# A change to a kernel

A Trainium2 kernel in raw Bass. Each change is traced through the code before it is run; then its result is given, and at the end why.

## The inputs

From the reference program:

~~~python
kernel_name = 'mk_seq_preln_d2_jaxref_r8_53b847'
~~~

The reference program's inputs, by name, type and shape:

~~~text
L0_attn_x: float32 [4, 1024, 128]
L0_attn_W_kv: float32 [128, 32]
L0_attn_g_kv: float32 [32]
L0_attn_W_kdec: float32 [32, 128]
L0_attn_W_vdec: float32 [32, 128]
L0_attn_W_q: float32 [128, 64]
L0_attn_W_qdec: float32 [64, 128]
L0_attn_W_krope: float32 [128, 512]
L0_attn_W_qrope: float32 [64, 512]
L0_attn_W_o: float32 [128, 128]
L0_ffn_router_w: float32 [128, 8]
L0_ffn_router_b: float32 [8]
L0_ffn_w1: float32 [8, 128, 1024]
L0_ffn_w2: float32 [8, 512, 128]
L1_attn_Wqkv: float32 [384, 128]
L1_attn_bqkv: float32 [384]
L1_attn_Wout: float32 [128, 128]
L1_attn_bout: float32 [128]
L1_attn_Wgate: float32 [128, 128]
L1_attn_bgate: float32 [128]
L1_attn_pos_bias: float32 [38, 16]
L1_ffn_ln_gamma: float32 [128]
L1_ffn_ln_beta: float32 [128]
L1_ffn_abel_w: float32 [128, 128]
L1_ffn_abel_b: float32 [128]
L1_ffn_moe_gate_w: float32 [128, 8]
L1_ffn_moe_gate_b: float32 [8]
L1_ffn_ew1: float32 [8, 128, 256]
L1_ffn_eb1: float32 [8, 256]
L1_ffn_ew2: float32 [8, 256, 128]
L1_ffn_eb2: float32 [8, 128]
L1_ffn_gens: float32 [3, 128, 128]
L1_ffn_gc_w: float32 [256, 1]
L1_ffn_gc_b: float32 [1]
~~~

## The kernel

This version passes the check below. Parts that the changes do not touch are left out, as marked.

~~~python
import numpy as np
import concourse.bass as bass
from concourse import mybir
from collections import namedtuple
from contextlib import ExitStack
F32 = mybir.dt.float32
F32R = mybir.dt.float32r
BF16 = mybir.dt.bfloat16
U32 = mybir.dt.uint32
ALU = mybir.AluOpType
ACT = mybir.ActivationFunctionType
AX = mybir.AxisListType
B, T, D = 4, 1024, 128
NT = B * T // 128
OFFS = sorted(set(range(33)) | {48, 64, 96, 128, 192})
NEG = -1.0e30
SCALE0 = float(1.0 / np.sqrt(np.float32(40.0)))
SCALE1 = float(8 ** -0.5)
FAR = (48, 64, 96, 128, 192)
WAY = 192
NE = NT + 7
FULL0 = -(-((B - 1) * T - 8 * 127) // 128)
class Lane:
    def __init__(self, eng, own):
        self.eng, self.own, self.n, self.met, self.stage = eng, own, 0, {}, 0
    def wait_ge(self, sem, n):
        n += sem.base
        if n > self.met.get(sem.h.name, 0):
            self.met[sem.h.name] = n
            self.eng.wait_ge(sem.h, n)
    def then(self, ins):
        self.n += 1
        ins.then_inc(self.own.h, 1)
        self.wait_ge(self.own, self.n)
# ... lines 35 to 37 left out
    def __init__(self, slots):
        self.slots, self.log, self.count, self.items = slots, {r: [] for r in slots}, {}, []
    def add(self, kind, *at, ring=None):
        n = self.count[kind] = self.count.get(kind, 0) + 1
        slot = before = None
        if ring:
            log, size = self.log[ring], self.slots[ring]
            slot, before = len(log) % size, log[-size] if len(log) >= size else None
            log.append((kind, n))
        w = Work(kind, n, at, slot, before)
        self.items.append(w)
        return w
# ... lines 50 to 58 left out
            except StopIteration:
                alive = False
    for _ in side:
        pass
def all_of(*parts):
    for part in parts:
        for _ in part:
            pass
class Program:
    def __init__(self, nc, ctx, a, out):
        self.nc, self.ctx, self.a, self.out = nc, ctx, a, out
        self.sems = {}
        self.full, self.read = {}, {}
        self.S = [ctx.enter_context(nc.psum_tensor(f"S{i}", [128, 1024], F32)) for i in range(3)]
        self.A = [ctx.enter_context(nc.psum_tensor(f"A{i}", [128, 512], F32)) for i in range(2)]
        self.order = Order({"S": 3, "A": 2, "C": 1, "P": 1, "L": 1, "V": 1, "X": 2})
        self.C, self.P, self.L, self.V = self.S[0], self.S[1], self.A[0], self.A[1]
        self.X = [self.S[2][:, 512 * i:512 * i + 512] for i in range(2)]
        self.x = self.sb(ctx, "x", [128, NT, D])
        self.big = self.sb(ctx, "big", [128, 12288])
        self.low = self.sb(ctx, "low", [128, 2048])
        self.mid = self.sb(ctx, "mid", [128, 2048])
        self.ident = self.sb(ctx, "ident", [128, 128])
        self.stats = self.sb(ctx, "stats", [128, 8, 6])
        self.mv = self.sb(ctx, "mv", [128, 8, 2])
        self.rs = self.sb(ctx, "rs", [128, 8])
        self.half = self.sb(ctx, "half", [128, 8])
        self.barriers = 0
    def sem(self, name):
        if name not in self.sems:
            self.sems[name] = Signal(self.ctx.enter_context(self.nc.semaphore(name)), 0)
        return self.sems[name]
    def again(self, name, old, value):
        self.sems[name] = Signal(self.sem(old).h, self.sem(old).base + value)
    def follow(self, kind, old):
        n = self.order.count[old] * (2 if old in BY_HALF else 1)
        self.again("pe_" + kind, "pe_" + old, n)
        self.again("rd_" + kind, "rd_" + old, n)
    def made(self, kind):
        return self.sem("pe_" + kind)
    def done(self, kind):
        return self.sem("rd_" + kind)
    def sb(self, st, name, shape, dt=F32):
        return st.enter_context(self.nc.sbuf_tensor(name, shape, dt))
def within(room, at, *shape, dt=F32):
    n = int(np.prod(shape))
    part = room[:, at:at + n]
    if dt != F32:
        part = part.bitcast(dt)
    names = "abcd"[:len(shape)]
    sizes = {c: m for c, m in zip(names[1:], shape[1:])}
    return part.rearrange(f"p ({' '.join(names)}) -> p {' '.join(names)}", **sizes) if len(shape) > 1 else part
def ln_stats(p, dve, ve, src, n):
    for i in range(n):
        ins = ve.bn_stats(p.stats[:, i, :], src[:, i, :])
    dve.then(ins)
def ln_mean(p, dve, ve, n):
    for i in range(n):
        ins = ve.bn_aggr(p.mv[:, i, :], p.stats[:, i, :])
    ins.then_inc(p.sem("v_mean").h, 1)
def ln_rstd(p, pool, ge, w, eps, n):
    pool.wait_ge(p.sem("v_mean"), w.n)
    pool.then(ge.tensor_scalar(p.rs[:, 0:n], p.mv[:, 0:n, 1], eps, 1.0, ALU.add, ALU.mult))
    ge.tensor_tensor(p.rs[:, 0:n], p.rs[:, 0:n], p.half[:, 0:n], ALU.pow).then_inc(p.sem("g_rstd").h, 1)
def ln_apply(p, ve, dst, src, some):
    for i in some:
        ins = ve.tensor_scalar(dst[:, i, :], src[:, i, :], p.mv[:, i, 0:1], p.rs[:, i:i + 1], ALU.subtract, ALU.mult)
    return ins
BY_HALF = ("mx", "st", "rope")
def free_half(p, lane, w, h):
    if w.before:
        kind, n = w.before
        lane.wait_ge(p.done(kind), 2 * n - 1 + h if kind in BY_HALF else n)
def free_slot(p, lane, w):
    if w.before:
        free_half(p, lane, w, 1)
def turn_over(te, p, dst, src, n):
    for i in range(n):
        ins = te.transpose(dst[:, 128 * i:128 * i + 128], src[:, i, :], p.ident[:])
    return ins
CAP, RW0 = B * T + 128, 132
class Route0:
    loads = ("rw", "iota", "rb", "tri", "one", "base", "first", "idn")
    def __init__(self, p, st):
        def sb(name, shape, dt=F32):
            return p.sb(st, name, shape, dt)
        self.xs = p.nc.dram_tensor("xs", (8 * CAP + 128, RW0), F32, kind="Internal").ap()
        self.small = {n: sb(n + "0", [128, w]) for n, w in
                      (("rw", 8), ("iota", 8), ("rb", 8), ("tri", 128), ("one", 128), ("base", 8), ("first", 8), ("idn", NT))}
        self.lg, self.m8, self.d8, self.ex, self.oh, self.pa = (sb(n, [128, 4, 8]) for n in ("lg0", "m80", "d80", "ex0", "oh0", "pa0"))
        self.hot = sb("hot0", [128, 32], BF16)
        self.tri, self.one = sb("tri16", [128, 128], BF16), sb("one16", [128, 128], BF16)
        self.i8, self.fi, self.sm, self.posf = sb("i80", [128, 4, 8], U32), sb("fi0", [128, 4]), sb("sm0", [128, 4]), sb("posf0", [128, 4])
        self.posu, self.share = [sb(f"posu0{q}", [128, 4], U32) for q in range(3)], sb("share", [128, 32])
        self.xr, self.xT = [], []
        self.n, self.slot = {}, {}
    def more_room(self, p, st):
        for q in (1, 2):
            self.xr.append(p.sb(st, f"xr{q}", [128, 4, RW0]))
            self.xT.append(p.sb(st, f"xrT{q}", [128, 512]))
    def pieces(self, o, b, h):
        o.add("ln1", b, h)
        yield
        self.n[b, h] = o.add("ln2", b, h).n
        yield
        o.add("rn", b, h)
        yield
        o.add("rT", b, h, ring="S")
        yield
        self.slot["rl", b, h] = o.add("rl", b, h, ring="S").slot
        yield
        o.add("rhot", b, h)
        yield
        self.slot["rk", b, h] = o.add("rk", b, h, ring="S").slot
        o.add("rpos", b, h)
        yield
        for i in range(4):
            o.add("send0", b, h, i)
            yield
def room0(w):
    return max(0, 2 * (w.at[0] - B + 1) + w.at[1] + 1) if w.at[0] == B - 1 else 0
def route0_tensor(p, r, pe, te, w):
    s, S, m, q = w.slot, p.S, r.small, room0(w)
    if w.kind == "rT":
        pe.wait_ge(p.sem("v_xr"), w.n)
        turn_over(te, p, S[s], r.xr[q][:, :, 0:128], 4).then_inc(p.made("rT").h, 1)
    elif w.kind == "rl":
        pe.wait_ge(p.sem("d_r0"), 16 * len(r.loads))
        pe.wait_ge(p.done("rT"), w.n)
        for i in range(4):
            ins = te.matmul(S[s][:, 8 * i:8 * i + 8], r.xT[q][:, 128 * i:128 * i + 128], m["rw"][:], start=True, stop=True)
        ins.then_inc(p.made("rl").h, 1)
    elif w.kind == "rk":
        pe.wait_ge(p.sem("v_hot"), w.n)
# ... lines 193 to 195 left out
        for i in range(4):
            ins = te.matmul(S[s][:, 64:72], r.one[:], r.hot[:, 8 * i:8 * i + 8], start=(i == 0), stop=(i == 3))
        ins.then_inc(p.made("rk").h, 1)
def route0_scalar(p, r, act, se, w):
    if w.kind == "rT":
        act.wait_ge(p.made("rT"), w.n)
        if not room0(w):
            act.wait_ge(p.made("wo"), 2 * (w.at[0] + 1))
            if w.n > 1:
                act.wait_ge(p.made("rl"), w.n - 1)
        se.activation(r.xT[room0(w)][:], p.S[w.slot][:, 0:512], ACT.Copy).then_inc(p.done("rT").h, 1)
    elif w.kind == "rhot":
        act.wait_ge(p.sem("v_negmax"), w.n)
        se.activation(r.ex[:], r.d8[:], ACT.Exp).then_inc(p.sem("a_ex").h, 1)
def route0_vector(p, r, dve, ve, w):
    S, s, m, q = p.S, w.slot, r.small, room0(w)
# ... lines 212 to 222 left out
    elif w.kind == "rl":
        dve.wait_ge(p.made("rl"), w.n)
        ve.tensor_tensor(r.lg[:], S[s][:, 0:32].rearrange("p (n e) -> p n e", e=8),
                         m["rb"][:, None, :].broadcast_to([128, 4, 8]), ALU.add).then_inc(p.done("rl").h, 1)
        dve.wait_ge(p.done("rl"), w.n)
        for i in range(4):
            ins = ve.max(r.m8[:, i, :], r.lg[:, i, :])
# ... lines 230 to 239 left out
            ve.tensor_copy(r.one[:], m["one"][:])
        ve.tensor_copy(r.hot[:], r.oh[:].rearrange("p n e -> p (n e)")).then_inc(p.sem("v_hot").h, 1)
    elif w.kind == "rpos":
        s = r.slot["rk", w.at[0], w.at[1]]
        dve.wait_ge(p.made("rk"), w.n)
        dve.then(ve.tensor_tensor(r.pa[:], S[s][:, 0:32].rearrange("p (n e) -> p n e", e=8), m["base"][:, None, :].broadcast_to([128, 4, 8]), ALU.add))
        ve.tensor_tensor(m["base"][:], m["base"][:], S[s][:, 64:72], ALU.add).then_inc(p.done("rk").h, 1)
        dve.then(ve.tensor_tensor(r.pa[:], r.pa[:], r.oh[:], ALU.mult))
        dve.then(ve.tensor_reduce(r.posf[:], r.pa[:], AX.X, ALU.add))
# ... lines 249 to 252 left out
def route0_gpsimd(p, r, pool, ge, w):
    if w.kind == "send0":
        q, i = room0(w), w.at[2]
        half = 2 * w.at[0] + w.at[1]
        pool.wait_ge(p.sem("v_pos0"), half + 1)
        pool.wait_ge(p.sem("v_xr"), half + 1)
        ge.indirect_dma_start(r.xs, bass.IndirectOffsetOnAxis(r.posu[q][:, i:i + 1], 0), r.xr[q][:, i, :], None).then_inc(p.sem("d_sc3" if q else "d_sc0").h, 16)
LAG = 4
NP0 = 6
NU = 8 * B
EARLY = 3
NEXT = {(3, 0): ("ln1",), (3, 2): ("ln2",), (3, 5): ("ln3",), (3, 6): ("ln4",), (3, 8): ("xnT",), (3, 10): ("kv",),
        (4, 0): ("kv2",), (4, 3): ("kv3",), (4, 4): ("kvT",), (4, 6): ("v",), (4, 10): ("cq",), (5, 2): ("ck",)}
TURNS = {}
for n, (name, i) in enumerate((("cq", 0), ("cq", 1), ("ck", 0), ("ck", 1))):
    for later, kind in enumerate(("rope", "spin", "high", "low")):
        at = 8 + 4 * n + later
        TURNS.setdefault((at // 12, at % 12), []).append((kind, name, i))
ROUTES = [((2, 3), (2, 4), (2, 6), (2, 8), (2, 10), (3, 0), (3, 2), (3, 4), (3, 5), (3, 6), (3, 7)),
          ((6, 4), (6, 5), (6, 7), (6, 9), (6, 11), (7, 1), (7, 3), (7, 4), (7, 5), (7, 6), (7, 7))]
class Attn0:
    names = ("wkd", "wvd", "wo0")
    def __init__(self, p, st, route):
        self.route = route
        def sb(name, shape, dt=F32):
            return p.sb(st, name, shape, dt)
# ... lines 279 to 286 left out
        self.xnT = within(p.mid, 0, T)
        self.kvs, self.kvT = sb("kvs", [128, 8, 32]), within(p.mid, T, T)
        self.CH = {n: within(p.big, 2 * T * i, 2, T, dt=F32R) for i, n in enumerate(("cq", "ck"))}
        self.RH = {n: within(p.big, 4 * T + 4 * T * i, 2, 2, T, dt=F32R) for i, n in enumerate(("cq", "ck"))}
        self.Q = [sb(f"Qp{i}", [128, 2, T], F32R) for i in range(4)]
        self.K = [sb(f"Kp{i}", [128, 2, T], F32R) for i in range(4)]
        self.V = [sb(f"V{i}", [128, 8, 16, 9]) for i in range(2)]
        self.P = [sb(f"P{i}", [128, 2, 512]) for i in range(NP0)]
        self.mx, self.first, self.mT = sb("mx", [128, 2, 8]), sb("first", [128, 2, 4]), sb("mT", [16, 128], F32R)
        self.oT, self.rec = sb("oT", [128, 512]), sb("rec", [128, 8, 2])
        self.at, self.aT = sb("at", [128, 8, 128]), sb("aT", [128, 512])
        route.xr.append(self.tB[:].rearrange("p h d -> p (h d)")[:, 0:4 * RW0].rearrange("p (n w) -> p n w", w=RW0))
        route.xT.append(self.aT)
        self.ln = {}
        self.items = self.order(p.order)
    def order(self, o):
        start = len(o.items)
        pend, tails = [], []
        routes = {(b, h): self.route.pieces(o, b, h) for b in range(B - 1) for h in range(2)}
        def maxima(u, i):
            if i == 0 and u > 0:
                o.add("mxT", u - 1, ring="S")
            if u < NU:
                o.add("mx", u, *pieces[i], ring="S")
        pieces = [(qt, part) for qt in range(7, -1, -1) for part in range(qt // 4 + 1)]
        def flush():
            two = (pend.pop(0), pend.pop(0))
            u, qh, kb = two[1].at[:3]
            o.add("pv", u, qh, two)
            if kb == 7:
                tails.append(tail(u))
        def tail(u):
            o.add("ao", u)
            yield
            o.add("oT", u, ring="S")
            if u % 8 == 7:
                for k in range(2):
                    yield
                    o.add("aT", u // 8, k, ring="S")
                    yield
                    o.add("wo", u // 8, k, ring="S")
        def attend(u):
            for qh in range(2):
                for kb in range(4 * qh + 4):
                    pend.append(o.add("st", u, qh, kb, max(0, 128 * (kb - 4 * qh)), ring="S"))
                    if len(pend) == LAG:
                        flush()
                    if tails and next(tails[0], 0) == 0:
                        tails.pop(0)
                    yield
        def beside(u, step):
            b, n = u // 8 + 1, u // 4 + 1
            for h in range(2):
                if u >= 8 and (u % 8, step) in ROUTES[h]:
                    next(routes[b - 2, h])
            if b < B:
                for kind in NEXT.get((u % 8, step), ()):
                    o.add(kind, b, ring="S" if kind in ("xnT", "kv", "kvT", "v", "cq", "ck") else None)
            if n < 2 * B:
                for kind, name, i in TURNS.get((u % 4, step), ()):
                    o.add(kind, n // 2, n % 2, name, i, ring="S" if kind == "rope" else None)
        def first(*kinds):
            for kind in kinds:
                if isinstance(kind, tuple):
                    o.add(kind[0], 0, 0, *kind[1:], ring="S" if kind[0] == "rope" else None)
                else:
                    o.add(kind, 0, ring="S" if kind in ("fuse", "xnT", "kv", "kvT", "v", "cq", "ck") else None)
        first("fuse", "ln1", "ln2", "ln3", "ln4", "xnT", ("rope", "cq", 0), ("spin", "cq", 0), ("high", "cq", 0), "kv", ("rope", "cq", 1),
              ("spin", "cq", 1), ("high", "cq", 1), ("low", "cq", 0), "kv2", "cq", ("low", "cq", 1), ("rope", "ck", 0), ("spin", "ck", 0),
              ("high", "ck", 0), "kv3", "kvT", ("rope", "ck", 1), ("spin", "ck", 1), ("high", "ck", 1), ("low", "ck", 0), "ck",
              ("low", "ck", 1), "v")
        for i in range(12 + EARLY):
            maxima(i // 12, i % 12)
        for u in range(NU):
            for step, _ in enumerate(attend(u)):
                i = 12 * (u + 1) + step + EARLY
                if i // 12 <= NU:
                    maxima(i // 12, i % 12)
                beside(u, step)
                if (u, step) == (NU - 1, 10):
                    o.add("tiles0", 0)
        while pend:
# ... lines 369 to 371 left out
def shipped(p, lane, u, *names):
    for name in names:
        lane.wait_ge(p.sem(f"d_{name[1]}{u % 4}"), 128 * (u // 4 + 1))
def blocks(w, pair):
    first = w.at[3] // 128
    some = [n for n in ((0, 3), (1, 2))[pair] if n >= first]
    return some, 2 - len(some)
def diagonal(w):
    u, qh, kb = w.at[:3]
    return 8 * u + kb + 1 if kb >= 4 * qh else 0
def rope_room(k, w):
    return (k.P[4], k.P[5]) if w.n in (2, 4) else (k.tA, k.tB)
def ship(k, u, name, high, dst, h):
    r, q = 16 * (2 * u % 8 + h), 8 * (2 * u % 16 + h)
    rope, content = k.RH[name][r:r + 16].bitcast(F32), k.CH[name][q:q + 8].bitcast(F32)
    for at, many, src in ((64, 2, rope[:, high]), (96, 1, content[:, high:high + 1]), (104, 2, content),
                          (0, 4, rope.rearrange("p a b t -> p (a b) t"))):
        yield dst[at:at + many * src.shape[0], h, :].bitcast(F32), src
def attn0_sync(p, k, f0, sp, ye):
# ... lines 391 to 400 left out
    for u in range(NU):
# ... lines 402 to 404 left out
        for name, tiles, high in (("cq", k.Q, 0), ("ck", k.K, 1)):
            dst = tiles[u % 4]
            if group:
                sp.wait_ge(p.sem("g_rope_l"), 4 * group - (2 if name == "cq" else 0))
            else:
                sp.wait_ge(p.sem("v_rope_l"), 2 if name == "cq" else 4)
            sp.wait_ge(p.done(name), b + 1)
            for h in range(1 if u == 1 or (u == 0 and name == "ck") else 2):
# ... lines 413 to 430 left out
def attn0_tensor(p, k, pe, te):
    S, A, W = p.S, p.A, k.W
    for w in k.items:
        s = w.slot
        if w.kind not in BY_HALF:
            free_slot(p, pe, w)
        if w.kind in ("rT", "rl", "rk"):
            route0_tensor(p, k.route, pe, te, w)
        if w.kind == "xnT":
            pe.wait_ge(p.sem("d_id"), 16)
            pe.wait_ge(p.sem("v_xn"), w.n)
            turn_over(te, p, S[s], k.xn, 8).then_inc(p.made("xnT").h, 1)
        elif w.kind == "fuse":
            pe.wait_ge(p.sem("d_wf"), 16 * 3)
            te.matmul(S[s][:, 0:512], k.wqT[:], k.P[0][0:64, 0, :], start=True, stop=True)
            te.matmul(S[s][:, 512:640], k.wqT[:], k.P[2][0:64, 0, 0:128], start=True, stop=True).then_inc(p.made("fuse").h, 1)
        elif w.kind == "kv":
            pe.wait_ge(p.done("xnT"), w.n)
            pe.wait_ge(p.sem("d_w"), WEIGHTS0)
            for i in range(8):
                ins = te.matmul(S[s][:, 32 * i:32 * i + 32], k.xnT[:, 128 * i:128 * i + 128], k.wkv[:], start=True, stop=True)
            ins.then_inc(p.made("kv").h, 1)
        elif w.kind == "kvT":
            pe.wait_ge(p.sem("v_kvn"), w.n)
            turn_over(te, p, S[s][0:32, :], k.kvs, 8).then_inc(p.made("kvT").h, 1)
        elif w.kind in ("cq", "ck"):
            if w.kind == "cq":
                pe.wait_ge(p.done("xnT"), w.n)
                pe.wait_ge(p.done("fuse"), 1)
            else:
                pe.wait_ge(p.done("kvT"), w.n)
                pe.wait_ge(p.sem("v_weights"), 1)
            weight, src = (k.wqd, k.xnT) if w.kind == "cq" else (W["wkd"], k.kvT)
# ... lines 464 to 467 left out
        elif w.kind == "v":
            pe.wait_ge(p.done("kvT"), w.n)
            pe.wait_ge(p.sem("v_weights"), 1)
            for i in range(8):
# ... lines 472 to 474 left out
        elif w.kind == "rope":
            b, g, name, i = w.at
            c = slice(512 * i, 512 * i + 512)
            pe.wait_ge(p.done("xnT"), b + 1)
            pe.wait_ge(p.done("fuse"), 1)
            pe.wait_ge(p.sem("d_c"), CONSTS0)
            for e in range(2):
                m = 256 * g + 128 * e
                free_half(p, pe, w, e)
                te.matmul(S[s][:, 512 * e:512 * e + 512], k.R[name][:, m:m + 128], k.xnT[:, c], start=True, stop=True).then_inc(p.made("rope").h, 1)
        elif w.kind == "mx":
            u, qt, part = w.at
            Q, K, n = k.Q[u % 4], k.K[u % 4], min(512, 128 * (qt + 1) - 512 * part)
            pe.wait_ge(p.sem("g_ones"), 1)
            shipped(p, pe, u, "cq", "ck")
            for h in range(2):
                free_half(p, pe, w, h)
                te.matmul(S[s][:, 512 * h:512 * h + n], Q[0:120, h, 128 * qt:128 * qt + 128],
                          K[0:120, h, 512 * part:512 * part + n], start=True, stop=True).then_inc(p.made("mx").h, 1)
        elif w.kind == "mxT":
            pe.wait_ge(p.done("mx"), 24 * w.n)
            te.transpose(S[s][0:16, 0:128], k.mx[:].rearrange("p h n -> p (h n)"), p.ident[:]).then_inc(p.made("mxT").h, 1)
        elif w.kind == "st":
            u, qh, kb, c = w.at
            Q, K = k.Q[u % 4], k.K[u % 4]
            pe.wait_ge(p.sem(f"d_m{u % 2}"), 16 * (u // 2 + 1))
            for h in range(2):
                free_half(p, pe, w, h)
                te.matmul(S[s][:, 512 * h + c:512 * h + 512], K[0:121, h, 128 * kb:128 * kb + 128],
                          Q[0:121, h, 512 * qh + c:512 * qh + 512], start=True, stop=True).then_inc(p.made("st").h, 1)
        elif w.kind == "pv":
            u, qh, two = w.at
            pe.wait_ge(p.done("v"), u // 8 + 1)
            pe.wait_ge(p.sem("v_zero"), 2)
            if u > 1:
                pe.wait_ge(p.done("ao"), u - 1)
            pe.wait_ge(p.done("st"), 2 * two[1].n)
            if diagonal(two[1]):
                pe.wait_ge(p.sem("g_causal"), diagonal(two[1]))
            for e in two:
                kb = e.at[2]
                for pair in range(2):
                    reached, skipped = blocks(e, pair)
                    for h in range(2 if reached else 0):
# ... lines 519 to 523 left out
        elif w.kind == "oT":
            pe.wait_ge(p.done("ao"), w.n)
            for i in range(4):
                ins = te.transpose(S[s][:, 128 * i:128 * i + 128], k.oT[:, 128 * i:128 * i + 128], p.ident[:])
            ins.then_inc(p.made("oT").h, 1)
        elif w.kind == "aT":
            b, half = w.at
            pe.wait_ge(p.done("oT"), 8 * (b + 1))
            for i, n in enumerate((0, 1, 3, 2)):
                ins = te.transpose(S[s][:, 128 * i:128 * i + 128], k.at[:, 4 * half + n, :], p.ident[:])
            ins.then_inc(p.made("aT").h, 1)
        elif w.kind == "wo":
            pe.wait_ge(p.done("aT"), w.n)
            pe.wait_ge(p.sem("d_w"), WEIGHTS0)
            for i in range(4):
                c = slice(128 * i, 128 * i + 128)
                ins = te.matmul(S[s][:, c], k.aT[:, c], W["wo0"][:], start=True, stop=True)
            ins.then_inc(p.made("wo").h, 1)
def attn0_scalar(p, k, act, se):
    S, a = p.S, p.a
# ... lines 544 to 548 left out
    for w in k.items:
        s = w.slot
        if w.kind in ("rT", "rhot"):
            route0_scalar(p, k.route, act, se, w)
        if w.kind == "xnT":
            act.wait_ge(p.made("xnT"), w.n)
            if w.n > 1:
                act.wait_ge(p.made("rope"), 16 * (w.n - 1))
            se.activation(k.xnT, S[s][:], ACT.Copy).then_inc(p.done("xnT").h, 1)
        elif w.kind == "fuse":
            act.wait_ge(p.made("fuse"), 1)
            se.activation(k.R["cq"][:], S[s][:, 0:512], ACT.Copy)
            se.activation(k.wqd[:], S[s][:, 512:640], ACT.Copy).then_inc(p.done("fuse").h, 1)
        elif w.kind == "high":
            b, g, name, i = w.at
            act.wait_ge(p.sem("v_spin"), w.n)
            if 2 * b + g:
                for u in range(8 * b + 4 * g - 4, 8 * b + 4 * g):
                    shipped(p, act, u, name)
            se.activation(k.RH[name][:, 0 if name == "cq" else 1, :, 512 * i:512 * i + 512], rope_room(k, w)[0][:], ACT.Copy).then_inc(p.sem("a_rope").h, 1)
        elif w.kind == "kv":
            act.wait_ge(p.made("kv"), w.n)
            if w.n > 1:
                act.wait_ge(p.made("kvT"), w.n - 1)
            kv = S[s][:, 0:256].rearrange("p (n d) -> p n d", d=32)
            se.activation(k.kvs[:], kv, ACT.Copy).then_inc(p.done("kv").h, 1)
        elif w.kind == "kvT":
            act.wait_ge(p.made("kvT"), w.n)
            act.wait_ge(p.sem("g_kvT0"), 1)
            if w.n > 1:
                act.wait_ge(p.made("ck"), w.n - 1)
            se.activation(k.kvT[0:32, :], S[s][0:32, :], ACT.Copy).then_inc(p.done("kvT").h, 1)
        elif w.kind in ("cq", "ck"):
            act.wait_ge(p.made(w.kind), w.n)
            if w.n > 1:
                for u in range(8 * w.n - 12, 8 * w.n - 8):
                    shipped(p, act, u, w.kind)
            se.activation(k.CH[w.kind][:, 0 if w.kind == "cq" else 1, :], S[s][:], ACT.Copy).then_inc(p.sem("a_high").h, 1)
        elif w.kind == "v":
            act.wait_ge(p.made("v"), w.n)
            act.wait_ge(p.sem("g_ones"), 1)
            if w.n > 2:
                act.wait_ge(p.made("pv"), 48 * (w.n - 2))
            se.activation(k.V[(w.n - 1) % 2][:, :, :, 0:8], S[s][:].rearrange("p (n h d) -> p n h d", n=8, h=16),
                          ACT.Copy).then_inc(p.done("v").h, 1)
            if w.n == 1:
                act.wait_ge(p.sem("v_rope_l"), 4)
                act.wait_ge(p.done("ck"), 1)
                for u, name, tiles, high in ((0, "ck", k.K, 1), (1, "cq", k.Q, 0), (1, "ck", k.K, 1)):
                    for rows, src in ship(k, u, name, high, tiles[u % 4], 1):
                        se.dma_start(rows, src).then_inc(p.sem(f"d_{name[1]}{u % 4}").h, 16)
        elif w.kind == "st":
            c = w.at[3]
            if w.n > NP0:
                act.wait_ge(p.made("pv"), (w.n - NP0 + 1) // 2)
            for h in range(2):
                act.wait_ge(p.made("st"), 2 * w.n - 1 + h)
                se.activation(k.P[(w.n - 1) % NP0][:, h, c:512], S[s][:, 512 * h + c:512 * h + 512], ACT.Exp, scale=SCALE0).then_inc(p.done("st").h, 1)
        elif w.kind == "ao":
            u = w.at[0]
            act.wait_ge(p.made("pv"), 6 * u + 6)
            if w.n > 1:
                act.wait_ge(p.made("oT"), w.n - 1)
            se.activation(k.oT[:], p.A[u % 2][:], ACT.Copy).then_inc(p.done("ao").h, 1)
        elif w.kind == "aT":
            act.wait_ge(p.made("aT"), w.n)
            if w.n > 1:
                act.wait_ge(p.made("wo"), w.n - 1)
            if w.at[0] > 0 and w.at[1] == 0:
                act.wait_ge(p.made("rl"), 2 * w.at[0])
            se.activation(k.aT[:], S[s][:, 0:512], ACT.Copy).then_inc(p.done("aT").h, 1)
def attn0_vector(p, k, f0, dve, ve):
    S, x = p.S, p.x
    ve.memset(k.later[:, 0:384], 0.0)
    for A in p.A:
        ve.memset(A[:], 0.0).then_inc(p.sem("v_zero").h, 1)
    for w in k.items:
        s = w.slot
        if w.kind in ("rn", "rl", "rhot", "rpos"):
            route0_vector(p, k.route, dve, ve, w)
        elif w.kind == "ln1" and len(w.at) == 2:
            b, h = w.at
            dve.wait_ge(p.done("wo"), 2 * b + h + 1)
            dve.wait_ge(p.sem("v_mean"), k.route.n[b, h] - 1)
            ln_stats(p, dve, ve, x[:, 8 * b + 4 * h:8 * b + 4 * h + 4, :], 4)
# ... lines 634 to 654 left out
        elif w.kind == "tiles0":
            dve.wait_ge(p.sem("d_f0"), 16 * len(f0.loads))
            dve.wait_ge(p.made("rope"), 16 * B)
            dve.wait_ge(p.made("v"), B)
            dve.wait_ge(p.done("rk"), 2 * (B - 1))
            tiles0(p, dve, ve, f0, 0)
        elif w.kind == "kv2":
            dve.wait_ge(p.done("kv"), w.n)
            if w.n == 1:
                dve.wait_ge(p.sem("v_spin"), 2)
# ... lines 665 to 674 left out
        elif w.kind in ("cq", "ck"):
            dve.wait_ge(p.sem("a_high"), 2 * w.n - (w.kind == "cq"))
            if w.n > 1:
                for u in range(8 * w.n - 12, 8 * w.n - 8):
# ... lines 679 to 682 left out
        elif w.kind == "rope":
            c = slice(512 * w.at[3], 512 * w.at[3] + 512)
            dve.wait_ge(p.made("rope"), 2 * w.n - 1)
            dve.wait_ge(p.sem("d_c"), CONSTS0)
            if w.n > 5:
# ... lines 688 to 696 left out
            for e in range(2):
                dve.wait_ge(p.made("rope"), 2 * w.n - 1 + e)
                ve.tensor_tensor(tA[:, e, :], S[s][:, 512 * e:512 * e + 512], k.cos[:, c], ALU.mult)
                ve.tensor_tensor(tB[:, e, :], S[s][:, 512 * e:512 * e + 512], k.sin[:, c], ALU.mult).then_inc(p.done("rope").h, 1)
        elif w.kind == "spin":
            tA, tB = rope_room(k, w)
            dve.wait_ge(p.done("rope"), 2 * w.n)
            ve.tensor_tensor(tA[:, 0, :], tA[:, 0, :], tB[:, 1, :], ALU.subtract)
            ve.tensor_tensor(tA[:, 1, :], tA[:, 1, :], tB[:, 0, :], ALU.add).then_inc(p.sem("v_spin").h, 1)
# ... lines 706 to 719 left out
                    ve.tensor_reduce(k.first[:, h, qt - 4:qt - 3], S[s][:, 512 * h:512 * h + 512], AX.X, ALU.max).then_inc(p.done("mx").h, 1)
# ... lines 721 to 733 left out
            ve.tensor_scalar(k.mT[:], S[s][0:16, 0:128], -1.0, None, ALU.mult).then_inc(p.done("mxT").h, 1)
        elif w.kind == "oT":
            u = w.at[0]
            r = u % 8
            o = S[s][:, 0:512].rearrange("p (n h d) -> p n h d", n=8, h=2)
            dve.wait_ge(p.made("oT"), w.n)
            dve.then(ve.reciprocal(k.rec[:, :, :, None], o[:, :, :, 8:9]))
            if u >= 8:
                dve.wait_ge(p.made("aT"), 2 * (u // 8))
            ve.tensor_tensor(k.at[:, :, 16 * r:16 * r + 16].rearrange("p n (h d) -> p n h d", h=2), o[:, :, :, 0:8],
                             k.rec[:, :, :, None].broadcast_to([128, 8, 2, 8]), ALU.mult).then_inc(p.done("oT").h, 1)
        elif w.kind == "wo":
            b, half = w.at
            xb = x[:, 8 * b + 4 * half:8 * b + 4 * half + 4, :].rearrange("p n d -> p (n d)")
            dve.wait_ge(p.made("wo"), w.n)
            ve.tensor_tensor(xb, xb, S[s][:, 0:512], ALU.add).then_inc(p.done("wo").h, 1)
def attn0_gpsimd(p, k, pool, ge):
    pool.then(ge.memset(p.half[:], -0.5))
    ge.memset(k.kvT, 0.0).then_inc(p.sem("g_kvT0").h, 1)
    for V in k.V:
        pool.then(ge.memset(V[:, :, :, 8:9], 1.0))
# ... lines 755 to 757 left out
    for w in k.items:
# ... lines 759 to 772 left out
        elif w.kind == "mxT":
            u = w.at[0]
            pool.wait_ge(p.done("mxT"), w.n)
            ge.dma_start(k.Q[u % 4][120:121, :, :].rearrange("p h (n d) -> p (h n) d", d=128).bitcast(F32),
                         k.mT[:].bitcast(F32)[:, None, :]).then_inc(p.sem(f"d_m{u % 2}").h, 16)
        elif w.kind == "st" and diagonal(w):
            u, qh, kb, c = w.at
            P = k.P[(w.n - 1) % NP0]
# ... lines 781 to 783 left out
def barrier(p, lane, eng):
    lane.stage += 1
    if lane.own:
        eng.drain().then_inc(p.sem("stage").h, 1)
    lane.wait_ge(p.sem("stage"), 4 * lane.stage)
SQ, DEG = 10, 9
NX, NH, NW, ND = 6, 4, 3, 5
DD = 3
EXP_AHEAD = 3
class Ahead1:
    def __init__(self, p, st):
        def sb(name, shape, dt=F32):
            return p.sb(st, name, shape, dt)
        self.wt = {n: sb(n, [128, 128]) for n in ("uq", "uk", "uv", "uw", "ug", "uo", "bo")}
        self.bias, self.ms, self.bq = sb("bias1", [128, 4]), sb("ms", [128, 5]), sb("bq", [128, 5])
        self.near, self.far = sb("near", [128, 2, 1024]), sb("far", [128, 3, 80])
        self.blk = sb("blk", [128, 16])
        self.yg = sb("yg", [128, 8, 128])
class Ffn0:
    loads = ("thr", "upto", "tix", "t128", "pads")
    def __init__(self, p, st, route):
        def sb(name, shape, dt=F32):
            return p.sb(st, name, shape, dt)
        self.route = route
        self.ys = p.nc.dram_tensor("ys", (B * T, 128), F32, kind="Internal").ap()
# ... lines 809 to 818 left out
        self.cnt, self.nt, self.left, self.cs, self.jump, self.upto17, self.done, self.done128 = (within(p.mid, at, 8) for at in rest)
# ... lines 820 to 830 left out
        self.hh = [sb(f"hh{i}", [128, 512]) for i in range(NH)]
        self.yo = [sb(f"yo{i}", [128, 128]) for i in range(4)]
        self.items = self.order(p.order)
    def order(self, o):
        start = len(o.items)
        def exponentials():
            o.add("gT", ring="S")
            for d in range(DEG - 1, 0, -1):
                o.add("ex", d, ring="S")
                yield
            o.add("fT", ring="S")
            for n in range(SQ):
                o.add("sq", n, ring="S")
                yield
            o.add("R", ring="S")
        one, two = (self.route.pieces(o, B - 1, h) for h in range(2))
        beside = {0: (one, two), 1: (one, two), 2: (one, two), 3: (one,), 4: (one, two), 5: (one, two), 6: (one, one, one, two),
                  7: (two, two, two, two)}
        for half in (one, one, two):
            next(half)
        steps = exponentials()
        for t in range(NE + DD):
            if t < NE:
                o.add("turn", t, ring="A")
                o.add("chose", t)
            for i in range(t + (t > 0), min(t + 2, NE)):
                o.add("pick", i)
            if 0 <= t - 1 < NE:
                o.add("up", t - 1, ring="S")
            if t >= DD:
                o.add("down", t - DD, ring="A")
            for half in beside.get(t, ()):
                next(half)
            if t == 3:
                o.add("G0")
            if t == 7:
                o.add("tiles0", 1)
            if t % 2 and t > 7:
                next(steps, None)
        all_of(one, two, steps)
        return o.items[start:]
# ... lines 872 to 875 left out
    def load(t):
        if t >= NX:
            sp.wait_ge(p.made("turn"), t - NX + 1)
            sp.wait_ge(p.sem("g_id"), t - NX + 1)
        row = ye.value_load(k.rowi[0:1, t:t + 1], min_val=0, max_val=8 * CAP)
        ye.dma_start(k.xg[t % NX], xs[bass.ds(row, 128), :]).then_inc(p.sem(f"d_xg{t % NX}").h, 16)
# ... lines 882 to 900 left out
def ffn0_tensor(p, k, pe, te):
    S, A = p.S, p.A
# ... lines 903 to 906 left out
        if w.kind in ("rT", "rl", "rk"):
# ... lines 908 to 954 left out
def ffn0_scalar(p, k, act, se):
    S, A = p.S, p.A
# ... lines 957 to 966 left out
        if w.kind in ("rT", "rhot"):
# ... lines 968 to 978 left out
def flat(t):
    return t[:].rearrange("p n d -> p (n d)")
# ... lines 981 to 1036 left out
    S, A, x = p.S, p.A, p.x
    for w in k.items:
        s = w.slot
        if w.kind in ("rn", "rl", "rhot", "rpos"):
# ... lines 1041 to 1140 left out
class Route1:
    loads = ("mw", "mb", "base", "first", "idt", "cols")
    def __init__(self, p, st, first):
        def sb(name, shape, dt=F32):
            return p.sb(st, name, shape, dt)
        def two(name, shape, dt=F32):
            return [sb(f"{name}{i}", shape, dt) for i in range(2)]
        self.xq = p.nc.dram_tensor("xq", (8 * CAP + 128, RW), F32, kind="Internal").ap()
# ... lines 1149 to 1160 left out
        self.bank, self.placed = {}, set()
    def add(self, o, kind, *at, ring=None, banks=None):
        if (kind, *at) not in self.placed:
            self.placed.add((kind, *at))
            w = o.add(kind, *at, ring=ring)
            if ring:
                self.bank[kind, at[0]] = banks[w.slot]
# ... lines 1168 to 1173 left out
        bank = r.bank["lg1", c]
# ... lines 1175 to 1179 left out
        bank = r.bank["rank", c]
# ... lines 1181 to 1188 left out
def route1_scalar(p, r, act, se, w):
    c = w.at[0]
    if w.kind == "copy":
        act.wait_ge(p.sem("v_n2"), c + 1)
        se.activation(r.n2[c % NQ1][1][:, :, 0:128], r.n2[c % NQ1][0][:, :, 0:128], ACT.Copy).then_inc(p.sem("a_n2").h, 1)
    elif w.kind == "nT":
        act.wait_ge(p.made("nT"), c + 1)
        act.wait_ge(p.sem("d_r1"), 16 * len(r.loads))
        se.activation(r.nT[:, c, :], r.bank["nT", c][:, 0:128 * G], ACT.Identity, bias=r.small["cols"][:, 2:3],
                      scale=r.small["cols"][:, 1:2]).then_inc(p.done("nT").h, 1)
def route1_stats(p, r, dve, ve, src):
    for i in range(G):
        ins = ve.bn_stats(r.stats[:, i, :], src[:, i, :])
    dve.then(ins)
    for i in range(G):
        ins = ve.bn_aggr(r.mv[:, i, :], r.stats[:, i, :])
    ins.then_inc(p.sem("v_qm").h, 1)
def route1_apply(r, ve, to, src):
    for i in range(G):
        ins = ve.tensor_scalar(to[:, i, :], src[:, i, :], r.mv[:, i, 0:1], r.rs[:, i:i + 1], ALU.subtract, ALU.mult)
    return ins
# ... lines 1210 to 1266 left out
    if w.kind in ("p1", "p2"):
# ... lines 1268 to 1279 left out
NQ = 4 * B * 2
NCH = 2 * B
PLACES = {(0, 0): (("xo", -3), ("vw", 0, 0), ("bo", 1)), (0, 2): (("xT1", 1),),
# ... lines 1283 to 1290 left out
        self.route = route
        def sb(name, shape, dt=F32):
            return p.sb(st, name, shape, dt)
        def two(name, shape):
            return [sb(f"{name}{i}", shape) for i in range(2)]
# ... lines 1296 to 1299 left out
        self.prod, self.sc, self.mx, self.mn = two("prod", [128, 5, 128]), two("sc", [128, 16, 69]), two("mx1", [128, 16]), two("mn1", [128, 16])
# ... lines 1301 to 1307 left out
    def order(self, o, X):
        start = len(o.items)
        slotted = ("vw", "aT1", "xT1", "wo1", "k1", "qg", "gg", "vt")
        self.slot = {}
        self.n = {}
        def piece(name, *at):
            w = o.add(name, *at, ring="X" if name in slotted else None)
            self.slot[name, at[0]], self.n[name, at[0]] = w.slot, w.n
        steps = {}
        for name, later, spot in STEPS1:
            steps.setdefault((later, spot), []).append((name, ()))
        for n, (later, spot) in enumerate(SENDS1):
            steps.setdefault((later, spot), []).append(("send", (n // 4, n % 4)))
        def routing(t, spot):
            for late in range(2, -1, -1):
                c = t // 4 - 3 - late
                if 0 <= c < NCH:
                    for name, more in steps.get((t % 4 + 4 * late, spot), ()):
                        self.route.add(o, name, c, *more, ring="X" if name in R1PE else None, banks=X)
        def place(c, i, spot):
            for name, later, *half in PLACES.get((i, spot), ()):
                if 0 <= c + later < NCH:
                    piece(name, c + later, *half)
            routing(4 * c + i, spot)
        for n in range(8):
            o.add("add", n)
        for name, *at in (("ln1", 0), ("ln2", 0), ("rstd", 0), ("ln3", 0), ("bo", 0), ("xT1", 0), ("ln1", 1), ("ln2", 1), ("rstd", 1), ("k1", 0, 0), ("k1", 0, 1),
                          ("qg", 0), ("qm", 0, 0), ("qm", 0, 1), ("gg", 0), ("vt", 0), ("ln3", 1)):
            piece(name, *at)
        o.add("pd", 0)
        for t in range(NT + 4):
            c, i = t // 4, t % 4
            if 0 <= t - 3 < NT:
                o.add("lt", t - 3)
            if t + 1 < NT:
                o.add("pd", t + 1)
            if t >= 4:
                self.slot["av", t - 4] = o.add("av", t - 4, ring="V").slot
            if 0 <= t - 3 < NT:
                o.add("pt", t - 3, ring="P")
            if 0 <= t - 1 < NT:
                o.add("fix", t - 1)
            if t < NT:
                o.add("sc", t, ring="C")
                o.add("lo", t, ring="L")
            if 0 <= t - 1 < NT:
                o.add("exp", t - 1)
            place(c, i, 0)
            if t >= 4:
                o.add("out", t - 4)
            place(c, i, 1)
            if c + 2 < NCH and i < 2:
                o.add("add", 4 * (c + 2) + 2 * i)
                o.add("add", 4 * (c + 2) + 2 * i + 1)
            place(c, i, 2)
        for name, c in (("xo", NCH - 2), ("aT1", NCH - 1), ("ga", NCH - 1), ("wo1", NCH - 1), ("xo", NCH - 1)):
            piece(name, c)
        return o.items[start:]
VO_LOADS = 16 * 9
def attn1_sync(p, k, one, f0, two, sp, ye):
    route = k.route
    ys = f0.ys.rearrange("(c p r) d -> c p (r d)", c=NCH, p=128)
    def load(c):
        ye.dma_start(one.yg[:, 4 * (c % 2):4 * (c % 2) + 4, :].rearrange("p i d -> p (i d)"), ys[c]).then_inc(p.sem(f"d_yg{c % 2}").h, 16)
# ... lines 1372 to 1390 left out
def attn1_tensor(p, k, one, pe, te):
    C, P, X, L, V = p.C, p.P, p.X, p.L, p.V
# ... lines 1393 to 1396 left out
        if w.kind in R1PE:
# ... lines 1398 to 1474 left out
def attn1_scalar(p, k, one, act, se):
    P, X = p.P, p.X
    for w in k.items:
        s = w.slot
        if w.kind in R1ACT:
# ... lines 1480 to 1554 left out
    C, X, L, V, x = p.C, p.X, p.L, p.V, p.x
# ... lines 1556 to 1564 left out
        if w.kind in R1DVE:
# ... lines 1566 to 1645 left out
        if w.kind in R1POOL:
# ... lines 1647 to 1683 left out
YW = 132
# ... lines 1685 to 1688 left out
    def __init__(self, p, st):
        shapes = (("aw", 128), ("abr", 128), ("gca", 128), ("gcb", 128), ("thr", 256), ("upto", 64), ("tix1", 7 * NE1), ("t128", NE1), ("pads", RW))
        self.small = {n: p.sb(st, n + "1", [128, w]) for n, w in shapes}
class Ffn1:
    def __init__(self, p, st, route, ahead):
        self.route, self.dd, self.loads, self.small = route, route.dd, ahead.loads, ahead.small
        def sb(name, shape, dt=F32):
            return p.sb(st, name, shape, dt)
        def two(name, shape, dt=F32):
            return [sb(f"{name}{i}", shape, dt) for i in range(2)]
        self.xq = route.xq
        self.yq = p.nc.dram_tensor("yq", (2 * B * T, YW), F32, kind="Internal").ap()
# ... lines 1701 to 1725 left out
        def routing(c, *kinds):
            for kind in kinds:
                ring, banks = rings.get(kind, (None, None))
                r.add(o, kind, c, ring=ring, banks=banks)
        def send(c, upto):
            for n in range(upto):
                r.add(o, "send", c, n // 4, n % 4)
# ... lines 1733 to 1825 left out
def ffn1_tensor(p, k, pe, te):
    S, A = p.S, p.A
# ... lines 1828 to 1830 left out
        if w.kind in R1PE:
# ... lines 1832 to 1868 left out
def ffn1_scalar(p, k, act, se):
    S = p.S
# ... lines 1871 to 1873 left out
        if w.kind in R1ACT:
# ... lines 1875 to 1924 left out
    S, A, x = p.S, p.A, p.x
# ... lines 1926 to 1935 left out
        if w.kind in R1DVE:
# ... lines 1937 to 2000 left out
        if w.kind in R1POOL:
# ... lines 2002 to 2029 left out
    route = Route0(p, ctx)
# ... lines 2031 to 2035 left out
    two = Ahead2(p, ctx)
    one = Ahead1(p, ones)
# ... lines 2038 to 2044 left out
    for kind, old in (("xT1", "xnT"), ("aT1", "aT"), ("k1", "turn"), ("gg", "wo"), ("qg", "up"), ("vt", "kv"), ("vw", "down"), ("sc", "sq"),
                      ("lo", "rk"), ("pt", "gT"), ("av", "ex"), ("wo1", "rl"), ("nT", "fuse"), ("lg1", "kvT"), ("ab", "cq"), ("rank", "ck"),
                      ("fold", "st"), ("turn1", "mx"), ("up1", "v"), ("down1", "mxT")):
# ... lines 2048 to 2065 left out
        def _(eng):
            sp, ye = Lane(eng, None), nc.sync
            attn0_sync(p, a0, f0, sp, ye)
            barrier(p, sp, ye)
            ffn0_sync(p, f0, one, sp, ye)
            barrier(p, sp, ye)
            attn1_sync(p, a1, one, f0, two, sp, ye)
            barrier(p, sp, ye)
            ffn1_sync(p, f1, sp, ye)
        @block.gpsimd
        def _(eng):
            pool, ge = Lane(eng, p.sem("own_pool")), nc.gpsimd
            attn0_gpsimd(p, a0, pool, ge)
            barrier(p, pool, ge)
            ffn0_gpsimd(p, f0, one, pool, ge)
            barrier(p, pool, ge)
            attn1_gpsimd(p, a1, one, pool, ge)
            barrier(p, pool, ge)
            ffn1_gpsimd(p, f1, pool, ge)
        @block.scalar
        def _(eng):
            act, se = Lane(eng, p.sem("own_act")), nc.scalar
            attn0_scalar(p, a0, act, se)
            barrier(p, act, se)
            ffn0_scalar(p, f0, act, se)
            barrier(p, act, se)
            attn1_scalar(p, a1, one, act, se)
            barrier(p, act, se)
            ffn1_scalar(p, f1, act, se)
        @block.vector
        def _(eng):
            dve, ve = Lane(eng, p.sem("own_dve")), nc.vector
            attn0_vector(p, a0, f0, dve, ve)
            barrier(p, dve, ve)
            ffn0_vector(p, f0, one, dve, ve)
            barrier(p, dve, ve)
            attn1_vector(p, a1, one, f0, dve, ve)
            barrier(p, dve, ve)
            ffn1_vector(p, f1, dve, ve)
        @block.tensor
        def _(eng):
            pe, te = Lane(eng, p.sem("own_pe")), nc.tensor
            attn0_tensor(p, a0, pe, te)
            barrier(p, pe, te)
            ffn0_tensor(p, f0, pe, te)
            barrier(p, pe, te)
            attn1_tensor(p, a1, one, pe, te)
            barrier(p, pe, te)
            ffn1_tensor(p, f1, pe, te)
def constants():
# ... lines 2116 to 2120 left out
    return {
        "ident": np.eye(128, dtype=np.float32),
        "cos": np.ascontiguousarray(np.tile(c[:16], (8, 1))),
        "sin": np.ascontiguousarray(np.tile(s[:16], (8, 1))),
        "tri": (k[:, None] < k[None, :]).astype(np.float32),
        "one": np.ones((128, 128), np.float32),
        "thr": spread(np.tile(128.0 * np.arange(32, dtype=np.float32), 8)),
# ... lines 2128 to 2130 left out
        "iota": np.tile(np.arange(8, dtype=np.float32), (128, 1)),
        "mqk": np.where(k[None, :] > k[:, None], NEG, 0.0).astype(np.float32),
    }
def rows(w, n=128):
    out = np.zeros((n,) + w.shape[1:], w.dtype)
    out[:w.shape[0]] = w
    return out
def spread(v):
    return np.broadcast_to(v[None, :], (128, v.shape[0]))
def halves(w):
    return w.reshape(w.shape[0], 2, 8, 2, 16).transpose(0, 1, 3, 2, 4).reshape(w.shape)
# ... lines 2142 to 2195 left out
def kernel(**inputs):
    import concourse.bacc as bacc
    from concourse.bass_utils import run_bass_kernel_spmd as run
    i = {k: np.asarray(v) for k, v in inputs.items()}
    nc = bacc.Bacc("TRN2", target_bir_lowering=False, num_devices=1)
    arrays = {"in_" + k: np.ascontiguousarray(v) for k, v in layout(i).items()}
    aps = {k[3:]: nc.dram_tensor(k, v.shape, mybir.dt.from_np(v.dtype), kind="ExternalInput").ap() for k, v in arrays.items()}
    out = nc.dram_tensor("out", (B * T, D), F32, kind="ExternalOutput").ap()
    program(nc, aps, out)
    r = run(nc, [arrays], core_ids=[0])
    return r.results[0]["out"].reshape(B, T, D)
~~~

## The check

Each version is built for the chip and then run in the instruction-level simulator with its race detector on. The run must end, and the outputs must be finite and agree with the reference within bounds. A version can fail by a data race, a semaphore race, a deadlock, NaN or inf, wrong values, a read of memory that it has not written, or a refusal by the build. The simulator fills memory that was never written with NaN and refuses most reads of bytes that still belong to an earlier tile.

## Change 1, to the kernel above

~~~diff
--- before.py
+++ after.py
@@ -71,8 +71,9 @@
         self.full, self.read = {}, {}
         self.S = [ctx.enter_context(nc.psum_tensor(f"S{i}", [128, 1024], F32)) for i in range(3)]
         self.A = [ctx.enter_context(nc.psum_tensor(f"A{i}", [128, 512], F32)) for i in range(2)]
-        self.order = Order({"S": 3, "A": 2, "C": 1, "P": 1, "L": 1, "V": 1, "X": 2})
+        self.order = Order({"M": 2, "E": 1, "S": 3, "A": 2, "C": 1, "P": 1, "L": 1, "V": 1, "X": 2})
         self.C, self.P, self.L, self.V = self.S[0], self.S[1], self.A[0], self.A[1]
+        self.E = self.S[2]
         self.X = [self.S[2][:, 512 * i:512 * i + 512] for i in range(2)]
         self.x = self.sb(ctx, "x", [128, NT, D])
         self.big = self.sb(ctx, "big", [128, 12288])
@@ -163,13 +164,13 @@
         yield
         o.add("rn", b, h)
         yield
-        o.add("rT", b, h, ring="S")
+        o.add("rT", b, h, ring="M")
         yield
-        self.slot["rl", b, h] = o.add("rl", b, h, ring="S").slot
+        self.slot["rl", b, h] = o.add("rl", b, h, ring="M").slot
         yield
         o.add("rhot", b, h)
         yield
-        self.slot["rk", b, h] = o.add("rk", b, h, ring="S").slot
+        self.slot["rk", b, h] = o.add("rk", b, h, ring="M").slot
         o.add("rpos", b, h)
         yield
         for i in range(4):
@@ -305,9 +306,9 @@
         routes = {(b, h): self.route.pieces(o, b, h) for b in range(B - 1) for h in range(2)}
         def maxima(u, i):
             if i == 0 and u > 0:
-                o.add("mxT", u - 1, ring="S")
+                o.add("mxT", u - 1, ring="M")
             if u < NU:
-                o.add("mx", u, *pieces[i], ring="S")
+                o.add("mx", u, *pieces[i], ring="M")
         pieces = [(qt, part) for qt in range(7, -1, -1) for part in range(qt // 4 + 1)]
         def flush():
             two = (pend.pop(0), pend.pop(0))
@@ -318,17 +319,17 @@
         def tail(u):
             o.add("ao", u)
             yield
-            o.add("oT", u, ring="S")
+            o.add("oT", u, ring="M")
             if u % 8 == 7:
                 for k in range(2):
                     yield
-                    o.add("aT", u // 8, k, ring="S")
+                    o.add("aT", u // 8, k, ring="M")
                     yield
-                    o.add("wo", u // 8, k, ring="S")
+                    o.add("wo", u // 8, k, ring="M")
         def attend(u):
             for qh in range(2):
                 for kb in range(4 * qh + 4):
-                    pend.append(o.add("st", u, qh, kb, max(0, 128 * (kb - 4 * qh)), ring="S"))
+                    pend.append(o.add("st", u, qh, kb, max(0, 128 * (kb - 4 * qh)), ring="E"))
                     if len(pend) == LAG:
                         flush()
                     if tails and next(tails[0], 0) == 0:
@@ -341,16 +342,16 @@
                     next(routes[b - 2, h])
             if b < B:
                 for kind in NEXT.get((u % 8, step), ()):
-                    o.add(kind, b, ring="S" if kind in ("xnT", "kv", "kvT", "v", "cq", "ck") else None)
+                    o.add(kind, b, ring="M" if kind in ("xnT", "kv", "kvT", "v", "cq", "ck") else None)
             if n < 2 * B:
                 for kind, name, i in TURNS.get((u % 4, step), ()):
-                    o.add(kind, n // 2, n % 2, name, i, ring="S" if kind == "rope" else None)
+                    o.add(kind, n // 2, n % 2, name, i, ring="M" if kind == "rope" else None)
         def first(*kinds):
             for kind in kinds:
                 if isinstance(kind, tuple):
-                    o.add(kind[0], 0, 0, *kind[1:], ring="S" if kind[0] == "rope" else None)
+                    o.add(kind[0], 0, 0, *kind[1:], ring="M" if kind[0] == "rope" else None)
                 else:
-                    o.add(kind, 0, ring="S" if kind in ("fuse", "xnT", "kv", "kvT", "v", "cq", "ck") else None)
+                    o.add(kind, 0, ring="M" if kind in ("fuse", "xnT", "kv", "kvT", "v", "cq", "ck") else None)
         first("fuse", "ln1", "ln2", "ln3", "ln4", "xnT", ("rope", "cq", 0), ("spin", "cq", 0), ("high", "cq", 0), "kv", ("rope", "cq", 1),
               ("spin", "cq", 1), ("high", "cq", 1), ("low", "cq", 0), "kv2", "cq", ("low", "cq", 1), ("rope", "ck", 0), ("spin", "ck", 0),
               ("high", "ck", 0), "kv3", "kvT", ("rope", "ck", 1), ("spin", "ck", 1), ("high", "ck", 1), ("low", "ck", 0), "ck",
@@ -500,7 +501,7 @@
             pe.wait_ge(p.sem(f"d_m{u % 2}"), 16 * (u // 2 + 1))
             for h in range(2):
                 free_half(p, pe, w, h)
-                te.matmul(S[s][:, 512 * h + c:512 * h + 512], K[0:121, h, 128 * kb:128 * kb + 128],
+                te.matmul(p.E[:, 512 * h + c:512 * h + 512], K[0:121, h, 128 * kb:128 * kb + 128],
                           Q[0:121, h, 512 * qh + c:512 * qh + 512], start=True, stop=True).then_inc(p.made("st").h, 1)
         elif w.kind == "pv":
             u, qh, two = w.at
@@ -603,7 +604,7 @@
                 act.wait_ge(p.made("pv"), (w.n - NP0 + 1) // 2)
             for h in range(2):
                 act.wait_ge(p.made("st"), 2 * w.n - 1 + h)
-                se.activation(k.P[(w.n - 1) % NP0][:, h, c:512], S[s][:, 512 * h + c:512 * h + 512], ACT.Exp, scale=SCALE0).then_inc(p.done("st").h, 1)
+                se.activation(k.P[(w.n - 1) % NP0][:, h, c:512], p.E[:, 512 * h + c:512 * h + 512], ACT.Exp, scale=SCALE0).then_inc(p.done("st").h, 1)
         elif w.kind == "ao":
             u = w.at[0]
             act.wait_ge(p.made("pv"), 6 * u + 6)
~~~

### Trace

1. The hunks in order.
 - Program: adds rings M (size 2) and E (size 1), and `self.E = self.S[2]`. S stays at size 3.
 - Route0.pieces: `rT`, `rl`, `rk` move from ring S to ring M.
 - Attn0.order: `mxT`, `mx`, `oT`, `aT`, `wo`, `xnT`, `kv`, `kvT`, `v`, `cq`, `ck`, `rope`, `fuse` move to M. `st` moves to E.
 - attn0_tensor `st`: output goes to `p.E[...]`.
 - attn0_scalar `st`: input comes from `p.E[...]`.

2. Ring semantics. `add` computes `len(log) % size` and `log[-size]` from one ring's own log. M therefore gives slots 0 and 1, indexed as S[0] and S[1]. E always gives slot 0, but `st` names p.E, which is S[2] (4 KiB per partition, two banks). Within attn0, M covers S[0] and S[1], and E covers S[2], so the sets are disjoint. Does every `st` access use p.E? The matmul and the Exp activation both do. The `pv` branch and the gpsimd `st` branch work from k.P. No printed `st` access still uses S[s].

3. Does the single E buffer order its reuse? For `st` n, `before` is ("st", n-1), and `free_half` waits for `done("st") >= 2(n-1)-1+h`. For n=1 there is no predecessor. For n=2, h=0 waits for 1 and h=1 for 2. For n=100 they wait for 197 and 198. Each exp adds one on done("st"), in order h=0, then h=1, so each 512-column bank is freed by its own reader. The total is 32*12 = 384 items; the last waits for 765 and 766. The reuse is ordered.

4. Can E deadlock? `st` n needs exp n-1, and that exp waits for `pv >= (n-1-6+1)//2`. For n=7 this is exp 6, with no wait. For n=8, exp 7 waits for pv 1. With LAG 4, pv 1 is added after `st` 4, earlier on the PE. For n=384, exp 383 waits for pv 189, and pv 190 was added after `st` 382. pv j waits for exp 2j, whose `st` is earlier. Every wait points backwards in the item order, so no cycle appears here.

5. Can M deadlock with two slots? An item waits for the reader of the M item two back. The printed readers sit at the item itself (among them `rT`, `kv`, `kvT`, `xnT`, `v` on ACT; `rl`, `rope`, `mxT`, `oT`, `wo` on DVE). `rk` is read by `rpos`, which is added before the next yield. Each waits only on PE work at or before its own item, as far as printed. The `cq`/`ck` DVE lines and much of `mx` are left out. No cycle is visible.

6. Other users of the moved generator. `Ffn0.order` builds `one, two = (self.route.pieces(o, B - 1, h) for h in range(2))`. It also still writes `o.add("up", t - 1, ring="S")`, and `gT`, `ex`, `fT`, `sq`, `R` on ring S. In ffn0, then, `rT`, `rl`, `rk` draw slots from M (S[0], S[1]), while `up` draws slots from S (S[0], S[1], S[2]). `route0_tensor` writes `S[s]` with `s, S = w.slot, p.S`. Do the two logs know each other? `before` comes from `log[-size]` of one ring only, so neither sees the other's occupant.

7. The slots with numbers. M items in attn0: mxT 32, mx 384, oT 32, aT 8, wo 8, six kinds times 4 = 24, fuse 1, rope 8 per batch = 32, and rT/rl/rk for 6 halves = 18. The sum is 539. The S log is empty when Ffn0 is ordered, since attn0 no longer adds to it. The trips are:
 - Before the loop: `one` yields ln1 and ln2; `two` yields ln1.
 - t=0: turn 0, `one` rn, `two` ln2. No S or M item.
 - t=1: `up` 0 on S, slot 0; `one` rT on M, 539 % 2 = 1, so S[1]; `two` rn.
 - t=2: `up` 1 on S, slot 1, so S[1], with before = None; `one` rl on M, slot 0, so S[0]; `two` rT on M, slot 1, so S[1].
 - t=3: `up` 2 in S[2].
 - t=4: `up` 3 in S[0]; `one` rk in S[1]; `two` rl in S[0].
 Had the parity been the other way, rT would have met `up` 0 in S[0] instead; the overlap does not depend on the count.

8. Follow S[1]. The PE writes `rT` of `one` by `turn_over(te, p, S[s], ..., 4)`, columns 0:512. ACT waits for made("rT") and reads `p.S[w.slot][:, 0:512]`. The PE's next S[1] writer is `up` 1. Its `before` is None, so `free_slot` has nothing to wait for. The full wait list of `up` is left out, but the ring log supplies none on done("rT"). Nor does one follow from the neighbours: `turn` 1 precedes `rT` in item order, so its consumer's progress does not imply that ACT has read `rT`.

9. The next S[1] writer after that is `rT` of `two`. Its M predecessor two back is `rT` of `one`, so `free_slot` waits for done("rT") and never for done("up"). Its other wait is v_xr. The evacuation of `up` 1 can still be running when the transpose overwrites the bank. The Trainium skill states that two engines on one PSUM bank and quadrant at once raise PSUM_COLLISION, and that bank use must be guarded by semaphore.

10. S[0] has the same fault. `rl` of `one` writes columns 0:32 of S[0] after waiting for d_r0 and done("rT"), plus an attn0 predecessor; done("up") for `up` 0 is in neither. Then `up` 3 has before = None, because the S log holds three entries and `log[-3]` is `up` 0. Corrected: it waits for `up` 0's reader, still not for `rl`'s DVE reader.

11. Do phase boundaries cover this? `barrier` separates attn0 from ffn0, so the empty S log at ffn0's start is harmless by itself. All the conflicting items lie inside ffn0, where no barrier stands. `follow` uses counts per kind, which do not change.

12. Weighing. attn0 traces clean on the printed lines. The fault comes first in ffn0 around t=1 and t=2: one PSUM buffer is handed out by two independent logs, so PE writes and ACT or DVE reads of the same bank have no ordering semaphore. Wrong values may follow, but the race detector should report the unordered accesses first. The forecast is a data race on S[1] or S[0] between `rT`/`rl`/`rk` and `up` in ffn0.

Verdict before the run: it fails with a data race (chance of passing: 3 in 100).

### Result

The version failed with a data race.

~~~text
PsumBankConflict: PSUM bank conflict (core 0): Activation READ(S1) and the earlier PE WRITE(S1) both use PSUM bank 2, partitions 0-31, and nothing orders them: the earlier instruction is PE instruction #3493 and engine Activation is only synchronized with PE instructions through #3488.
Prior Instruction I-23387 :  PE Matmult out=[dt.float32@S1_set+384:[[1024, 128], [1, 128]]] in=[dt.float32@xgT1_set:[[128, 128], [1, 128]], dt.float32@we1_set+384:[[1024, 128], [1, 128]]] start_tensor_calc=True stop_tensor_calc=True tile_size=(128, 128) tile_position=(0, 0) 
Current Instruction I-8007 : ACT Activation wait:S[pe_rT]>=7 out=[dt.float32@xrT1_set:[[512, 128], [1, 512]]] in=[dt.float32@S1_set:[[1024, 128], [1, 512]], 0, 1, 0] func=ActivationFunctionType.Copy  update:S[rd_rT]++1
~~~

## Trying a fix

Steps 7 and 8 found this: `rT` number 7 drew S1 from ring M while `up` 1, the `we1` matmul #3493, drew it from ring S. Activation is ordered only through PE #3488. In `Ffn0.order` the routing pieces must draw from ring S; in attn0 they keep ring M.

~~~diff
--- before.py
+++ after.py
@@ -158,5 +158,5 @@
             self.xr.append(p.sb(st, f"xr{q}", [128, 4, RW0]))
             self.xT.append(p.sb(st, f"xrT{q}", [128, 512]))
-    def pieces(self, o, b, h):
+    def pieces(self, o, b, h, ring="M"):
         o.add("ln1", b, h)
         yield
@@ -165,11 +165,11 @@
         o.add("rn", b, h)
         yield
-        o.add("rT", b, h, ring="M")
+        o.add("rT", b, h, ring=ring)
         yield
-        self.slot["rl", b, h] = o.add("rl", b, h, ring="M").slot
+        self.slot["rl", b, h] = o.add("rl", b, h, ring=ring).slot
         yield
         o.add("rhot", b, h)
         yield
-        self.slot["rk", b, h] = o.add("rk", b, h, ring="M").slot
+        self.slot["rk", b, h] = o.add("rk", b, h, ring=ring).slot
         o.add("rpos", b, h)
         yield
@@ -845,5 +845,5 @@
                 yield
             o.add("R", ring="S")
-        one, two = (self.route.pieces(o, B - 1, h) for h in range(2))
+        one, two = (self.route.pieces(o, B - 1, h, "S") for h in range(2))
         beside = {0: (one, two), 1: (one, two), 2: (one, two), 3: (one,), 4: (one, two), 5: (one, two), 6: (one, one, one, two),
                   7: (two, two, two, two)}
~~~

All printed ffn0 users of the three S tensors then share one log, so each reuse waits for its previous reader. The S log starts empty there, and the barrier covers what attn0 left behind. The attn0 split stays, and the run had already reached ffn0. Counts per kind are unchanged, so `follow` keeps its bases. The remaining risk is a left-out line in ffn0 or ffn1 that relies on the old slot phase. Chance of passing: 93 in 100.

The patched version passed the check.

The pass confirms that routing and `up` share ring S in ffn0 without the conflict; it does not prove the left-out waits of `up` in general, and the patched version was not run on a chip. The patch cures the fault. It gives up the M ring for ffn0's two routing halves only and keeps attn0's split. The try states as fact that matmul #3493 is `up` 1; the lines of `up` are left out, so that is likely.

## Why change 1 failed

The deciding rule, within a phase one log per physical buffer unless other waits order its users, comes from the code: `Order.add` takes `before` from one ring's log. Before the change, routing and `up` shared ring S, so `free_slot` found the true last occupant. A chip is exposed too: the Trainium skill's PSUM page says such overlap raises PSUM_COLLISION and corrupts reads, and columns 384 to 511 could be overwritten before the copy. Not run on a chip.

The trace in hindsight. Step 8 decided it, and the 539 of step 7 recounts correctly.

Step 7 is false in "`one` rk in S[1]; `two` rl in S[0]": 542 % 2 = 0 puts `rk` in S[0], and 543 % 2 = 1 puts `rl` in S[1]. Step 10's "`up` 3 has before = None" is false, and that step itself corrects it to `up` 0. Step 5's "Each waits only on PE work" is too narrow: the printed ACT branches of `kvT` and `v` also wait for `g_kvT0` and `g_ones`. This did not affect the verdict.

Steps 2, 5 and 8 rested partly on left-out lines; the message settles the doubt about unseen waits for its own pair. The further overlaps of steps 9 and 10 were not reported; the patched version lacks them, since one log orders all these items.

To carry over. When items move to a new PSUM slot ring, find every phase that calls the shared generator and check that no other ring still hands out the same buffers there, unless other waits order the two rings' users, because a per-ring log alone cannot order them.
